# A change to a kernel

A Trainium2 kernel in raw Bass for eight cores. Each change is traced through the code before it is run; then its result is given, and at the end why.

## The inputs

From the reference program:

~~~python
kernel_name = 'mk_adaln_attn_ffn_d1_seqx_r4_9bdb05'
~~~

The reference program's inputs, by name, type and shape, before any split over the cores:

~~~text
x: float32 [4, 512, 512]
cond_2048: float32 [4, 512]
L0_cond_W_ih: float32 [512, 1536]
L0_cond_W_hh: float32 [512, 1536]
L0_cond_b_ih: float32 [1536]
L0_cond_b_hh: float32 [1536]
L0_attn_w_q_a: float32 [512, 384]
L0_attn_q_a_ln: float32 [384]
L0_attn_w_q_b: float32 [384, 3072]
L0_attn_w_kv_a: float32 [512, 192]
L0_attn_kv_a_ln: float32 [128]
L0_attn_w_kv_b: float32 [128, 4096]
L0_attn_w_out: float32 [2048, 512]
L0_cond2_rms_weight: float32 [512]
L0_cond2_Wk: float32 [512, 512]
L0_cond2_Wo: float32 [512, 512]
L0_cond2_ln_gamma: float32 [512]
L0_cond2_ln_beta: float32 [512]
L0_ffn_W_up: float32 [2048, 512]
L0_ffn_W_gate: float32 [2048, 512]
L0_ffn_W_down: float32 [512, 2048]
~~~

## The kernel

This version passes the check below. Parts that the changes do not touch are left out, as marked.

~~~python
from contextlib import ExitStack
import concourse.bass as bass
import numpy as np
from concourse import mybir
F32 = mybir.dt.float32
F16 = mybir.dt.float16
BF16 = mybir.dt.bfloat16
ACT = mybir.ActivationFunctionType
ALU = mybir.AluOpType
AX_X = mybir.AxisListType.X
NCORES = 8
P = 128
B, T, D = 4, 512, 512
HALVES = NCORES // B
C = D // P
NT = T // P
NH = 16
QL, KL = 384, 128
DN, DR, DV = 128, 64, 128
# ... lines 20 to 22 left out
TO = T // HALVES
NO = TO // P
NBLK, BLK = 8, T // 8
QSCALE = float(1.0 / np.sqrt(DN + DR))
RMS_EPS = 1e-6
TERN_EPS = 1e-8
UP = 64.0
# ... lines 30 to 36 left out
HALF_P = P // 2
WIDTHS = (P, HALF_P)
TILES = [(0, P)] + [(start, HALF_P) for start in range(P, T, HALF_P)]
UNITS = [(q, tuple(range(h, h + P // width))) for q, (_, width) in enumerate(TILES) for h in range(0, NH, P // width)]
NU = len(UNITS)
FIRST = [next(g for g, unit in enumerate(UNITS) if unit[0] == q) for q in range(len(TILES))]
FIRST_UNIT = {P: 13, HALF_P: 12}
LATENT = {P: dict(q=(1, 2, 3), kv=(4, 5), keep_q=3, keep_kv=5, squares=(4, 6), keys=7, sums=(7, 8), mean=8, diagonal=9,
                  spread=11, scale=11, parts=12, rows=13),
          HALF_P: dict(q=(1, 1, 2), kv=(2, 3), keep_q=2, keep_kv=3, squares=(3, 4), keys=5, sums=(7, 7), mean=7,
                       diagonal=8, spread=10, scale=10, parts=11, rows=12)}
PACE = {P: 3, HALF_P: 6}
PHASES = {P: dict(project_rope=1, project=1, copy_q=1, rotate=2, scores_latent=6, scores_rope=6, row_max=6, exponent=7,
                  normalise=7, turn_probs=9, copy_probs=9, values=11, copy_o=11, output=14),
          HALF_P: dict(project_rope=1, project=1, copy_q=1, rotate=1, scores_latent=4, scores_rope=5, row_max=5,
                       exponent=6, normalise=6, turn_probs=8, copy_probs=8, values=12, copy_o=12, output=15)}
SPLIT_PHASES = dict(low_q=2, low_probs=9)
SPLIT = len(TILES) - 2
# ... lines 55 to 63 stand in the diff
def flat(x):
    return x.rearrange("p a b -> p (a b)")
def rope_leads(g):
    return len(UNITS[g][1]) > 1 or UNITS[g][1][0] % 2 == 0
def ropes_until(g):
    return sum(rope_leads(i) for i in range(g + 1))
def background():
    parts = {}
    at = 0
    for g, (q, _) in enumerate(UNITS[:FIRST[-1]]):
        pace = TILES[q][1]
        if g == FIRST[q]:
            at = max(at, sum(TILES[q]) + FIRST_UNIT[pace])
        before_last = q == len(TILES) - 2
        phases = {**PHASES[pace], **(SPLIT_PHASES if before_last else AT_END[pace].get(FIRST[q + 1] - g, {}))}
        for name, phase in phases.items():
            parts.setdefault(at + phase, []).append((name, g))
        if g + 1 in FIRST:
            parts.setdefault(at + phases["output"], []).append(("add_attention", g))
            parts.setdefault(at + phases["output"] + 1, []).append(("sum_blocks", g))
        at += PACE[pace]
    late = {part for step, names in parts.items() if step >= T for part in names}
    assert late == {(name, FIRST[-1] - 1) for name in ("values", "copy_o", "output", "add_attention", "sum_blocks")}
    return {step: names for step, names in parts.items() if step < T}
def key_chunks(q):
    end = sum(TILES[q])
    return [(k, min(P, end - k * P)) for k in range((end + P - 1) // P)]
def build(nc, a):
    tern_scratch = nc.dram_tensor("tern_scratch", [3, P, C * F], F16, kind="Internal").ap()
    with ExitStack() as ctx:
        def sem(name):
            return ctx.enter_context(nc.semaphore(name))
        def sb(stack, name, shape, dt=F32):
            return stack.enter_context(nc.sbuf_tensor(name, shape, dt))
        bank = [ctx.enter_context(nc.psum_tensor(f"bank{i}", [P, 512], F32)) for i in range(8)]
        ident = sb(ctx, "ident", [P, P])
# ... lines 100 to 102 left out
        x1_t = sb(ctx, "x1_t", [P, C, T])
# ... lines 104 to 111 left out
        with ExitStack() as st:
            recurrence_and_attention(nc, a, tern_scratch, sem, lambda *r: sb(st, *r), bank, ident, ones, minus_half,
                                     x1_t, block_parts, w_scale, late, tern, ld_tern, mix_w, small, ld_small)
        with ExitStack() as st:
            mixing_and_expert(nc, a, sem, lambda *r: sb(st, *r), bank, ident, ones, minus_half, x1_t, block_parts, w_scale,
                              tern, ld_tern, mix_w, small, ld_small)
def recurrence_and_attention(nc, a, tern_scratch, sem, sb, bank, ident, ones, minus_half, x1_t, block_parts, w_scale, late,
# ... lines 119 to 128 left out
    wqk = wqk_mem[:].bitcast(F16).rearrange("p (h s n) -> p h s n", h=NH, s=2)
# ... lines 130 to 144 left out
    prob, prob_t = (fold_flat[:, i * 2 * T:(i + 1) * 2 * T].rearrange("p (s n) -> p s n", s=2) for i in range(2))
# ... lines 146 to 157 left out
    kv_rows = x_t[:, 2].rearrange("p (k n) -> p k n", k=NT)
# ... lines 159 to 163 left out
    rope = sb("rope", [P, T])
    rope_q = sb("rope_q", [P, 2, T])
# ... lines 166 to 177 left out
    q_t = sb("q_t", [P, 2, P])
    q_rot = sb("q_rot", [P, 2, P])
    split_q = flat(q_t[:]).bitcast(F16).rearrange("p (i s n) -> p i s n", i=2, s=2)
    split_prob = flat(prob_t).bitcast(F16).rearrange("p (i s n) -> p i s n", i=2, s=2)
    split_kv = raw[:, 0].bitcast(F16).rearrange("p (s n) -> p s n", s=2)
    split_rows = raw[:, 1].bitcast(F16).rearrange("p (s k n) -> p s k n", s=2, k=NT)
    negmax = sb("negmax", [P, 2])
# ... lines 185 to 190 stand in the diff
        return n_bank if g > FIRST[-1] and (g - FIRST[-1]) % 2 else s_bank
    ld_whh = [sem(f"ld_whh{c}") for c in range(C)]
    ld_wih = [sem(f"ld_wih{c}") for c in range(C)]
    ld_x = [sem("ld_x_first"), sem("ld_x_rest")]
    ld_const = sem("ld_const")
    ld_att = sem("ld_att")
    ld_lat_w = [sem("ld_w_qa"), sem("ld_w_kva")]
# ... lines 198 to 214 left out
    keys_high, keys_low, q_low, probs_low = sem("keys_high"), sem("keys_low"), sem("q_low"), sem("probs_low")
# ... lines 216 to 228 left out
    tr_mm, pt_done, pv_mm, o_done, y_mm, x1_done = (sem("tr_mm"), sem("pt_done"), sem("pv_mm"), sem("o_done"),
                                                    sem("y_mm"), sem("x1_done"))
    GI_STEP = 2
    N_GI = 2 * GC * (NT - 1)
# ... lines 233 to 239 left out
    START = {start + width: q for q, (start, width) in enumerate(TILES[:-1])}
    def latent_at(t):
        for end, q in START.items():
            phases = LATENT[TILES[q][1]]
# ... lines 244 to 247 left out
    def vector_has_work(t):
# ... lines 249 to 251 left out
        head, k = divmod(t - FOLD_STEP, FOLD_PACE)
        if 0 <= head < NH and (k != 1 or head % 2 == 0):
            return True
        _, r, phases = latent_at(t)
        return r is not None and r in [phases[name] for name in ("keep_q", "keep_kv", "mean", "diagonal", "scale", "parts")]
# ... lines 257 to 268 left out
    with nc.Block() as block:
        @block.sync
        def _(sp):
# ... lines 272 to 312 left out
            sp.wait_ge(r_and_s, 2 * T)
            sp.wait_ge(n_put, T)
            sp.wait_ge(rz_put, T)
# ... lines 316 to 318 left out
        def _(pe):
# ... lines 320 to 338 left out
            def fold_vo(head, half):
                if half == 0 and head == 0:
                    pe.wait_ge(gi_kept, GC * (NT - 1))
                elif half == 0:
                    pe.wait_ge(vo_out, head)
                cols = slice(half * D // 2, half * D // 2 + D // 2)
# ... lines 345 to 373 left out
            def latent_q(q, m):
                start, width = TILES[q]
                if m == 0:
# ... lines 377 to 382 left out
                    elif q > SPLIT:
                        pe.wait_ge(q_low, FIRST[q] - SPLIT_UNIT)
                    else:
                        pe.wait_ge(q_copied, FIRST[q])
# ... lines 387 to 393 left out
            def latent_kv(q, i):
                start, width = TILES[q]
                if i == 0 and q > 0:
                    pe.wait_ge(rot_done, FIRST[q])
# ... lines 398 to 404 left out
            def square_sums(q, half):
                width = TILES[q][1]
                pe.wait_ge(sq_done, 2 * q + 1 + half)
                if half == 0:
                    if q > 0:
                        pe.wait_ge(o_done, FIRST[q])
# ... lines 411 to 430 left out
            def value_rows(q):
                start, width = TILES[q]
                pe.wait_ge(lat_done, 4 * q + 1)
                if q > SPLIT:
                    pe.wait_ge(probs_low, FIRST[q] - SPLIT_UNIT)
                elif q > 0:
                    pe.wait_ge(pt_done, FIRST[q])
                first, end = start // P * P, start + width
                pe.transpose(turn_bank[0:end - first, 0:P], kv_t[:, first:end], ident[:]).then_inc(kvr_mm, 1)
            def project_rope(g):
                q, heads = UNITS[g]
                width = TILES[q][1]
                if g == FIRST[q]:
                    pe.wait_ge(krot_done, q + 1)
                    pe.wait_ge(qlat_parts, q + 1)
                    if q == 0:
                        pe.wait_ge(rope_out, NH // 2)
                else:
                    pe.wait_ge(rot_done, g)
                for i in range(max(len(heads) // 2, 1)):
                    for m in range(QC):
                        for n, (w, part) in enumerate(PRODUCTS):
                            mm = pe.matmul(rope_bank[:, i * width:i * width + width],
                                           w_rope[:, heads[0] // 2 + i, w, m * P:m * P + P], q_parts[:, part, m, 0:width],
                                           start=(m == 0 and n == 0), stop=(m == QC - 1 and n == 2))
                mm.then_inc(rope_mm, 1)
# ... lines 457 to 470 stand in the diff
            def scores_latent(g):
                q, _ = UNITS[g]
                start, width = TILES[q]
                end = start + width
                if q >= SPLIT:
                    pe.wait_ge(q_low, g - SPLIT_UNIT + 1)
                    if g == FIRST[q]:
                        pe.wait_ge(keys_low, 2 * (q - SPLIT) + 3)
                else:
                    pe.wait_ge(q_copied, g + 1)
                if g > FIRST[-1]:
                    pe.wait_ge(exp_done, g - 1)
                elif g > 0:
                    pe.wait_ge(exp_done, g)
                if q >= SPLIT:
                    for n, (w, part) in enumerate(PRODUCTS):
                        pe.matmul(score_bank(g)[:, 0:end], split_q[:, g % 2, w], split_kv[:, part, 0:end],
                                  start=(n == 0), stop=False, skip_group_check=True)
                    return
                pe.matmul(score_bank(g)[:, 0:end], q_t[:, g % 2], kv_t[:, 0:end], start=True, stop=False,
                          skip_group_check=True)
            def scores_rope(g):
                q, _ = UNITS[g]
                start, width = TILES[q]
                end, mask = start + width, sum(w for w in WIDTHS if w > width)
                pe.wait_ge(rot_done, g + 1)
                pe.matmul(score_bank(g)[:, start:end], ident_bf[:], causal[:, mask:mask + width], start=False, stop=False,
                          skip_group_check=True)
                pe.matmul(score_bank(g)[:, 0:end], q_rot[:, g % 2], k_rot[:, 0:end], start=False, stop=True,
                          skip_group_check=True).then_inc(s_mm, 1)
            def turn_probs(g):
                q, _ = UNITS[g]
                pe.wait_ge(norm_done, g + 1)
                if g == FIRST[q]:
                    if q >= SPLIT:
                        pe.wait_ge(keys_low, 2 * (q - SPLIT) + 4)
                    else:
                        pe.wait_ge(kvr_done, q + 1)
                if g == NU - 1:
                    pe.wait_ge(exp_done, g)
                elif g > SPLIT_UNIT:
                    pe.wait_ge(probs_low, g - SPLIT_UNIT)
                elif g > 0:
                    pe.wait_ge(pt_done, g)
                for k, rows in key_chunks(q):
                    tr = pe.transpose(turned_bank(g)[0:rows, k * P:k * P + P], prob[:, g % 2, k * P:k * P + rows], ident[:])
                tr.then_inc(tr_mm, 1)
            def values(g):
                q, _ = UNITS[g]
                if q >= SPLIT:
                    pe.wait_ge(probs_low, g - SPLIT_UNIT + 1)
                else:
                    pe.wait_ge(pt_done, g + 1)
                if g == FIRST[q]:
                    pe.wait_ge(lat_done, 4 * q + 4)
                else:
                    pe.wait_ge(o_done, g)
# ... lines 528 to 533 stand in the diff
                                           stop=(k == len(chunks) - 1 and n == 2))
                    mm.then_inc(pv_mm, 1)
                    return
                for k, rows in chunks:
                    mm = pe.matmul(o_bank[:, 0:P], kv_rows[0:rows, k, :], prob_t[0:rows, g % 2, k * P:k * P + P],
                                   start=(k == 0), stop=(k == len(chunks) - 1))
                mm.then_inc(pv_mm, 1)
            def output(g):
                q, heads = UNITS[g]
                width = TILES[q][1]
                pe.wait_ge(o_done, g + 1)
                if g == FIRST[q] and q > 0:
                    pe.wait_ge(x1_done, q)
                for i, head in enumerate(heads):
                    for c in range(C):
                        for n, (w, part) in enumerate(PRODUCTS):
                            mm = pe.matmul(y_bank[:, c * width:c * width + width], wvo[:, head, w, c * P:c * P + P],
                                           o_parts[:, g % 2, part, i * width:i * width + width],
                                           start=(head == 0 and c == 0 and n == 0),
                                           stop=(head == NH - 1 and c == C - 1 and n == 2), skip_group_check=True)
                mm.then_inc(y_mm, 1)
# ... lines 555 to 557 left out
            def between(t):
# ... lines 559 to 561 left out
                if 0 <= head < NH:
                    if k == 0:
                        fold_qk(head)
                    elif k < 3:
# ... lines 566 to 569 left out
                q, r, phases = latent_at(t)
                if r is not None:
                    for m in range(QC):
                        if r == phases["q"][m]:
                            latent_q(q, m)
                    for i in range(2):
                        if r == phases["kv"][i]:
                            latent_kv(q, i)
                    if r == phases["keys"]:
                        spread_keys(q)
                    for i in range(2):
                        if r == phases["sums"][i]:
                            square_sums(q, i)
                    if r == phases["spread"]:
                        spread_rms(q)
                    if r == phases["rows"]:
                        value_rows(q)
                for name, g in parts_at.get(t, ()):
                    if name == "output":
                        output(g)
                    elif name == "values":
                        values(g)
                    elif name == "turn_probs":
                        turn_probs(g)
                    elif name == "scores_latent":
                        scores_latent(g)
                    elif name == "scores_rope":
                        scores_rope(g)
                    elif name == "project":
                        project(g)
                    elif name == "project_rope" and rope_leads(g):
                        project_rope(g)
            busy = set(range(GI_STEP, GI_STEP + N_GI))
            busy.update(FOLD_STEP + FOLD_PACE * head + k for head in range(NH) for k in range(3))
            for at, parts in parts_at.items():
# ... lines 605 to 611 stand in the diff
            for c in range(C):
                pe.wait_ge(ld_wih[c], 16)
                for g, out in enumerate((q_bank, y_bank, s_bank)):
                    for k in range(C):
                        m = g * C + k
                        mm = pe.matmul(out[:, k * P:k * P + P], w_ih[:, c, m * P:m * P + P], x_t[:, c, 0:P],
                                       start=(c == 0 and k == 0), stop=(c == C - 1), skip_group_check=True)
# ... lines 619 to 623 left out
            for t in range(T):
                between(t)
                if t not in busy:
                    if t > 0:
                        pe.wait_ge(turned, 3 * t)
                    stay_warm(rz_bank[0:1, 2 * P:4 * P], w_high[:, 0, 0:2 * P], WARM)
                step(t)
            last = len(TILES) - 1
# ... lines 632 to 673 stand in the diff
        def _(act):
            def split_high(c):
                act.wait_ge(ld_whh[c], 16)
                act.activation(w_high[:, c], w_raw[:, c], ACT.Copy).then_inc(w_split[0], 1)
            def split_low(c):
                act.wait_ge(w_split[1], c + 1)
                act.activation(w_low[:, c], w_raw[:, c], ACT.Copy, scale=LOW).then_inc(w_split[2], 1)
            def keep_gate_input(i):
                tile, m = divmod(i, GC)
                act.wait_ge(gi_mm, GATES + i - GC + 1)
                act.activation(gate_in[:, m, tile * P:tile * P + P], (rope_bank, s_bank)[i % 2][:, 0:P], ACT.Identity,
                               scale=UP * (2 if m >= 2 * C else 1), bias=in_bias[:, m:m + 1]).then_inc(gi_kept, 1)
            def step(t):
                act.wait_ge(r_pre, t + 1)
                act.activation(n_coef[:, :, 3], pre[:, 0], ACT.Tanh, scale=0.5 / UP).then_inc(r_and_s, 1)
                act.wait_ge(z_pre, t + 1)
                act.activation(h_coef[:, :, 2], pre[:, 1], ACT.Tanh, scale=-0.5 / UP).then_inc(z_gate, 1)
                act.wait_ge(n_pre, t + 1)
                act.activation(h_arg[:, :, 1:4:2], n_sum[:, :, 5].unsqueeze(2).to_broadcast([P, C, 2]), ACT.Tanh,
                               scale=0.5 / UP).then_inc(n_gate, 1)
                if t + 1 < T:
                    put_rz(t + 1)
            def keep_state(t):
                act.wait_ge(h_done, 2 * t + 3)
                if t + 1 < T:
                    act.activation(h_arg[:, :, 0:3:2], h_full[:, :, 4].unsqueeze(2).to_broadcast([P, C, 2]), ACT.Copy,
                                   scale=1.0 / UP).then_inc(h_put, 1)
                    put_n(t + 1)
                act.wait_ge(h_low, t + 2)
                act.activation(hist[:, :, :, t].rearrange("p s c -> p c s"), h_parts[:, :, 4:6], ACT.Copy
                               ).then_inc(h_kept, 1)
            def put_n(t):
                act.activation(n_terms[:, :, 5], gate_in[:, 2 * C:, t], ACT.Copy).then_inc(n_put, 1)
            def put_rz(t):
                act.activation(turn_cells[:, :, 0], gi_cells[:, :, t], ACT.Copy).then_inc(rz_put, 1)
# ... lines 709 to 713 left out
            def split_latent_weights(i):
                c = i % C
                act.wait_ge(ld_lat_w[i // C], 16)
                if i < C:
                    act.activation(w_qa[:, 0, c], qa_raw[:, c], ACT.Copy, scale=UP).then_inc(lat_w_high, 1)
                else:
                    act.activation(w_kva[:, 0, c], kva_raw[:, c], ACT.Copy, scale=UP).then_inc(lat_w_high, 1)
            def squares(q, i):
# ... lines 722 to 725 left out
                ms = slice(0, QC) if i == 0 else slice(QC, QC + 1)
                act.activation(lat_sq[:, ms, 0:width], lat_raw[:, ms, 0:width], ACT.Square).then_inc(sq_done, 1)
            def keep_keys(q):
                start, width = TILES[q]
                act.wait_ge(dup_mm, q + 1)
                act.activation(k_rot[:, start:start + width], rope_bank[:, 2 * P:2 * P + width], ACT.Copy
                               ).then_inc(krot_done, 1)
            def keep_value_rows(q):
                rows = key_chunks(q)[-1][1]
                act.wait_ge(kvr_mm, q + 1)
                if q > 0:
                    act.wait_ge(pv_mm, FIRST[q])
                if q >= SPLIT:
                    act.activation(split_rows[0:rows, 0, NT - 1, :], turn_bank[0:rows, 0:P], ACT.Copy
                                   ).then_inc(keys_high, 1)
                    return
                act.activation(kv_rows[0:rows, TILES[q][0] // P, :], turn_bank[0:rows, 0:P], ACT.Copy
                               ).then_inc(kvr_done, 1)
            def copy_q(g):
                act.wait_ge(proj_mm, g + 1)
# ... lines 746 to 752 stand in the diff
                act.wait_ge(max_done, g + 1)
                if g >= 2:
                    act.wait_ge(tr_mm, g - 1)
                act.activation(prob[:, g % 2, 0:end], score_bank(g)[:, 0:end], ACT.Exp, bias=negmax[:, g % 2:g % 2 + 1],
                               accum_out=row_sum[:, g % 2:g % 2 + 1]).then_inc(exp_done, 1)
            def keys_before(i):
                act.wait_ge(tern_done, 2 * NPIECE)
                act.wait_ge((lat_done, kvr_done)[i], (4 * SPLIT, SPLIT)[i])
                if i == 0:
                    act.activation(split_kv[:, 0, 0:SPLIT_KEYS], kv_t[:, 0:SPLIT_KEYS], ACT.Copy).then_inc(keys_high, 1)
                else:
                    act.activation(split_rows[:, 0, 0:SPLIT_KEYS // P], kv_rows[:, 0:SPLIT_KEYS // P], ACT.Copy
                                   ).then_inc(keys_high, 1)
            def new_keys(q):
                start, width = TILES[q]
                act.activation(split_kv[:, 0, start:start + width], kv_t[:, start:start + width], ACT.Copy
                               ).then_inc(keys_high, 1)
            def query_high(q):
                width = TILES[q][1]
                act.wait_ge(lat_done, 4 * q + 4)
                act.activation(q_parts[:, 0, :, 0:width], q_lat[:, :, 0:width], ACT.Copy).then_inc(qlat_high, 1)
            def output_high(g):
                act.wait_ge(pv_mm, g + 1)
                if g >= 2:
                    act.wait_ge(y_mm, g - 1)
                act.activation(o_parts[:, g % 2, 0], o_bank[:, 0:P], ACT.Copy).then_inc(o_high, 1)
            def copy_probs(g):
                chunks = key_chunks(UNITS[g][0])
                act.wait_ge(tr_mm, g + 1)
                if g >= 2:
                    act.wait_ge(pv_mm, g - 1)
# ... lines 784 to 789 stand in the diff
                    k, rows = part
                    cp = act.activation(out[0:rows, k * P:k * P + P], turn_bank[0:rows, k * P:k * P + P], ACT.Copy)
                cp.then_inc(pt_done, 1)
            def between(t):
                if 0 <= (k := t - GI_STEP) < N_GI and k % 2 == 1:
                    keep_gate_input(GC + k // 2)
                head, k = divmod(t - FOLD_STEP, FOLD_PACE)
                if 0 <= head < NH:
                    if k == 0:
# ... lines 799 to 801 left out
                        act.activation(wqk[:, head, 0], q_bank[:, 0:QL], ACT.Copy, scale=UP).then_inc(qk_high, 1)
                    elif k == 1 and head % 2 == 0:
                        pair = head // 2
                        act.wait_ge(ld_rope[pair % 2], pair // 2 * 16 + 16)
                        act.activation(w_rope[:, pair, 0], w_rope_in[:, pair % 2], ACT.Copy, scale=UP
                                       ).then_inc(rope_high, 1)
                    elif k == 2:
                        act.wait_ge(vo_mm, head + 1)
                        act.activation(wvo[:, head, 0], rope_bank[:], ACT.Copy, scale=UP).then_inc(vo_high, 1)
# ... lines 811 to 815 left out
                if 0 <= i < 2 * C and k == 0:
                    act.wait_ge(ld_mix, 16 * (i + 1))
                    act.activation(mix_w[i // C][:, i % C, 0], mix_in, ACT.Copy, scale=UP).then_inc(mix_high, 1)
                if 0 <= t - SPLIT_STEP < 2:
                    keys_before(t - SPLIT_STEP)
                q, r, phases = latent_at(t)
                if r is not None:
                    for i in range(2):
                        if r == phases["squares"][i]:
                            squares(q, i)
                    if r == phases["keys"]:
                        keep_keys(q)
                    if r == phases["parts"]:
# ... lines 829 to 833 left out
                for name, g in parts_at.get(t, ()):
                    if name == "copy_o":
                        output_high(g)
                    elif name == "copy_probs":
                        copy_probs(g)
                    elif name == "exponent":
                        exponent(g)
                    elif name == "copy_q":
                        copy_q(g)
# ... lines 843 to 849 left out
            act.activation(n_terms[:, :, 0], state_bias[:, 2 * C:], ACT.Copy, scale=UP)
            act.wait_ge(bias_step, 4)
            act.wait_ge(gi_mm, 1)
            for m in range(C):
                kept = act.activation(gate_in[:, m, 0:P], q_bank[:, m * P:m * P + P], ACT.Identity, scale=UP,
                                      bias=in_bias[:, m:m + 1])
            kept.then_inc(gi_first, 1)
            act.activation(h_arg[:, :, 0:3:2], h0[:].unsqueeze(2).to_broadcast([P, C, 2]), ACT.Copy).then_inc(h_put, 1)
# ... lines 858 to 860 left out
            for t in range(T):
# ... lines 862 to 864 left out
            last = len(TILES) - 1
            output_high(FIRST[-1] - 1)
            for i in range(2):
                squares(last, i)
            keep_keys(last)
            query_high(last)
            new_keys(last)
# ... lines 872 to 886 stand in the diff
            act.wait_ge(blocks_summed, NBLK)
            act.activation(block_parts[:, 0], block_t[:], ACT.Copy).then_inc(blocks_high, 1)
        @block.vector
        def _(dve):
            def split_rest(c):
                dve.wait_ge(w_split[0], c + 1)
                dve.tensor_tensor(w_raw[:, c], w_raw[:, c], w_high[:, c], ALU.subtract).then_inc(w_split[1], 1)
            def keep_first_inputs(g, bank):
                cells = slice(g * C, g * C + C)
                return dve.scalar_tensor_tensor(
                    gate_in[:, cells, 0:P], bank[:].rearrange("p (k n) -> p k n", k=C), UP * (2 if g == 2 else 1),
                    in_bias[:, cells].unsqueeze(2).to_broadcast([P, C, P]), ALU.mult, ALU.add)
            def step(t):
# ... lines 900 to 904 left out
                dve.transpose(turn[:, 0, :, 1:33], rz_bank[:, 0:P]).then_inc(turned, 1)
                dve.transpose(turn[:, 1, 0:C // 2, 1:33], rz_bank[:, P:P + HALF_P]).then_inc(turned, 1)
                gate(0, r_pre)
                dve.transpose(turn[:, 1, C // 2:, 1:33], rz_bank[:, P + HALF_P:2 * P]).then_inc(turned, 1)
# ... lines 909 to 919 left out
                dve.tensor_tensor(h_parts[:, :, 4], h_full[:, :, 4], h_parts[:, :, 5], ALU.subtract).then_inc(h_low, 1)
            def keep_latents(q, i):
                start, width = TILES[q]
                dve.wait_ge(lat_mm, 2 * q + (0 if i == 0 else 1) + 1)
                if i == 0:
                    dve.tensor_scalar(lat_raw[:, 0:QC, 0:width],
                                      q_bank[:, 0:QL].rearrange("p (m n) -> p m n", m=QC)[:, :, 0:width],
                                      1.0 / (UP * UP), None, ALU.mult).then_inc(raw_done, 1)
# ... lines 928 to 942 left out
            def mean_squares(q):
                rows = TILES[q][1]
# ... lines 945 to 962 left out
            def query_low(q):
                width = TILES[q][1]
                dve.wait_ge(qlat_high, q + 1)
                dve.tensor_tensor(q_parts[:, 1, :, 0:width], q_lat[:, :, 0:width], q_parts[:, 0, :, 0:width],
                                  ALU.subtract).then_inc(qlat_parts, 1)
            def rotate(g):
                q, heads = UNITS[g]
                start, width = TILES[q]
                dve.wait_ge(rope_mm, ropes_until(g))
                if g >= 2:
                    dve.wait_ge(s_mm, g - 1)
                for i, head in enumerate(heads):
                    rows = slice(head % 2 * DR, head % 2 * DR + DR)
                    for j in range(2):
                        mul = dve.tensor_tensor(q_rot[j * DR:j * DR + DR, g % 2, i * width:i * width + width],
                                                rope_bank[rows, i // 2 * width:i // 2 * width + width],
                                                rope_q[rows, j, start:start + width], ALU.mult)
                mul.then_inc(rot_done, 1)
            def low_keys_before(i):
# ... lines 982 to 987 left out
                dve.tensor_tensor(out, whole, high, ALU.subtract).then_inc(keys_low, 1)
            def low_new_keys(q):
                start, width = TILES[q]
                dve.wait_ge(keys_high, 2 * (q - SPLIT) + 3)
                dve.tensor_tensor(split_kv[:, 1, start:start + width], kv_t[:, start:start + width],
                                  split_kv[:, 0, start:start + width], ALU.subtract).then_inc(keys_low, 1)
            def low_new_rows(q):
                rows = key_chunks(q)[-1][1]
                dve.wait_ge(keys_high, 2 * (q - SPLIT) + 4)
                dve.tensor_tensor(split_rows[0:rows, 1, NT - 1, :], turn_bank[0:rows, 0:P],
# ... lines 998 to 1006 stand in the diff
                low = dve.tensor_tensor(split_prob[:, g % 2, 1, 0:whole], turned_bank(g)[:, 0:whole],
                                        split_prob[:, g % 2, 0, 0:whole], ALU.subtract)
                if rows < P:
                    low = dve.tensor_tensor(split_prob[0:rows, g % 2, 1, k * P:k * P + P],
                                            turn_bank[0:rows, k * P:k * P + P],
                                            split_prob[0:rows, g % 2, 0, k * P:k * P + P], ALU.subtract)
                low.then_inc(probs_low, 1)
            def row_max(g):
                end = sum(TILES[UNITS[g][0]])
                dve.wait_ge(s_mm, g + 1)
                dve.tensor_reduce(negmax[:, g % 2:g % 2 + 1], score_bank(g)[:, 0:end], AX_X, ALU.max, negate=True
                                  ).then_inc(max_done, 1)
            def normalise(g):
                end = sum(TILES[UNITS[g][0]])
# ... lines 1021 to 1023 left out
                dve.tensor_scalar(prob[:, g % 2, 0:end], prob[:, g % 2, 0:end], row_inv[:, g % 2:g % 2 + 1], None,
                                  ALU.mult).then_inc(norm_done, 1)
            def copy_o(g):
                dve.wait_ge(o_high, g + 1)
                dve.tensor_tensor(o_parts[:, g % 2, 1], o_bank[:, 0:P], o_parts[:, g % 2, 0], ALU.subtract
                                  ).then_inc(o_done, 1)
            def add_attention(q):
                start, width = TILES[q]
                dve.wait_ge(y_mm, FIRST[q + 1] if q + 1 < len(TILES) else NU)
                dve.scalar_tensor_tensor(x1_t[:, :, start:start + width],
                                         y_bank[:, 0:C * width].rearrange("p (c n) -> p c n", c=C), 1.0 / UP,
                                         x1_t[:, :, start:start + width], ALU.mult, ALU.add).then_inc(x1_done, 1)
            def ternary(j):
                if j > 0:
                    i, half = divmod(j - 1, 2)
                    at = slice(half * HALF_TW, half * HALF_TW + HALF_TW)
                    w = i // (NPIECE // 3)
                    if half == 0 and i >= 2:
                        dve.wait_ge(tern_stored, 16 * (i - 1))
                    dve.wait_ge(below_done, j)
                    dve.scalar_tensor_tensor(tern_piece[i % 2][:, at], raw[:, i % 2, at], limits[:, 0, w:w + 1],
                                             below[(j - 1) % 2], ALU.is_gt, ALU.subtract).then_inc(tern_done, 1)
                if j < 2 * NPIECE:
                    i, half = divmod(j, 2)
# ... lines 1048 to 1057 left out
            def sum_blocks(q):
                start, width = TILES[q]
                dve.wait_ge(x1_done, q + 1)
                for n in range(NBLK):
                    if start < n * BLK + BLK <= start + width:
                        dve.tensor_reduce(block_t[:, :, n:n + 1], x1_t[:, :, n * BLK:n * BLK + BLK], AX_X, ALU.add
                                          ).then_inc(blocks_summed, 1)
            def between(t):
                head, k = divmod(t - FOLD_STEP, FOLD_PACE)
                if 0 <= head < NH:
                    if k == 0:
                        dve.wait_ge(qk_high, head + 1)
                        dve.scalar_tensor_tensor(wqk[:, head, 1], q_bank[:, 0:QL], UP, wqk[:, head, 0], ALU.mult,
                                                 ALU.subtract).then_inc(qk_out, 1)
                    elif k == 1 and head % 2 == 0:
                        pair = head // 2
                        dve.wait_ge(rope_high, pair + 1)
                        dve.scalar_tensor_tensor(w_rope[:, pair, 1], w_rope_in[:, pair % 2], UP, w_rope[:, pair, 0],
                                                 ALU.mult, ALU.subtract).then_inc(rope_out, 1)
                    elif k == 2:
                        dve.wait_ge(vo_high, head + 1)
                        dve.scalar_tensor_tensor(wvo[:, head, 1], rope_bank[:], UP, wvo[:, head, 0], ALU.mult,
                                                 ALU.subtract).then_inc(vo_out, 1)
# ... lines 1081 to 1095 left out
                if 0 <= i < 2 * C and k in (1, 2):
                    cols = slice((k - 1) * D // 2, k * D // 2)
# ... lines 1098 to 1103 left out
                q, r, phases = latent_at(t)
# ... lines 1105 to 1122 left out
                for name, g in parts_at.get(t, ()):
# ... lines 1124 to 1133 left out
                    elif name == "rotate":
                        rotate(g)
                    elif name == "add_attention":
                        add_attention(UNITS[g][0])
                    elif name == "sum_blocks":
                        sum_blocks(UNITS[g][0])
            for x, value in ((n_coef[:, :, 0], 0.0), (n_coef[:, :, 1:3], 1.0), (n_coef[:, :, 4:6], 1.0), (n_bank[:], 0.0),
                             (h_coef[:, :, 0], 0.0), (h_coef[:, :, 1], -1.0), (h_coef[:, :, 3], 1.0),
                             (h_coef[:, :, 4], UP / 2), (h_coef[:, :, 5], 1.0), (h_coef[:, :, 6], 1.0 / LOW),
                             (h_coef[:, :, 7], 0.0), (h_parts[:], 0.0), (rz_bank[:], 0.0)):
# ... lines 1144 to 1151 left out
            for cells in (slice(0, 2 * C), slice(2 * C, GC)):
                dve.tensor_scalar(in_bias[:, cells], in_bias[:, cells], UP, None, ALU.mult).then_inc(bias_step, 1)
            dve.wait_ge(cleared, 1)
            dve.tensor_scalar(h_parts[:, :, 6], h0[:], UP / LOW, None, ALU.mult)
            dve.tensor_scalar(h_parts[:, :, 5], h0[:], UP, None, ALU.mult).then_inc(h_done, 1)
            dve.wait_ge(h_done, 1)
            dve.scalar_tensor_tensor(h_parts[:, :, 4], h0[:], UP, h_parts[:, :, 5], ALU.mult, ALU.subtract
# ... lines 1159 to 1165 left out
                kept = keep_first_inputs(g, out)
            kept.then_inc(gi_first, 1)
            for t in range(T):
                step(t)
                between(t)
            last = len(TILES) - 1
            copy_o(FIRST[-1] - 1)
# ... lines 1173 to 1199 stand in the diff
            add_attention(last)
            sum_blocks(last)
            dve.wait_ge(blocks_high, 1)
            dve.tensor_tensor(block_parts[:, 1], block_t[:], block_parts[:, 0], ALU.subtract)
        @block.gpsimd
        def _(pool):
            def load_raw(i, k):
# ... lines 1207 to 1214 left out
            def roots(q):
                rows = TILES[q][1]
                pool.wait_ge(ms_done, 2 * q + 2)
                pool.tensor_tensor(rms[0:rows], rms[0:rows], minus_half[0:rows, 0:1].to_broadcast([rows, 2]), ALU.pow
# ... lines 1219 to 1237 left out
def mixing_and_expert(nc, a, sem, sb, bank, ident, ones, minus_half, x1_t, block_parts, w_scale, tern, ld_tern, mix_w,
# ... lines 1239 to 1279 left out
    with nc.Block() as block:
# ... lines 1281 to 1287 left out
        def _(pe):
# ... lines 1289 to 1327 left out
            def expand(e):
                up, gate = bank[4 + 2 * (e % 2)], bank[5 + 2 * (e % 2)]
                for w, weights, out in ((0, up_w, up), (1, gate_w, gate)):
                    if e == 0:
                        pe.wait_ge(ld_tern[w], 16)
                    for half, part in enumerate((x_hi, x_lo)):
                        for c in range(C):
                            if e == 0 and w == 0:
                                pe.wait_ge((xhi_done, xlo_done)[half], c + 1)
# ... lines 1337 to 1339 left out
            def contract(e):
                for half, part in enumerate((h_hi, h_lo)):
                    pe.wait_ge((hhi_done, hlo_done)[half], e + 1)
# ... lines 1343 to 1357 left out
        def _(act):
            act.wait_ge(keys_mm, 1)
            act.activation(key_terms[:, :, 0, :], keys_bank[:, 0:C * NBLK].rearrange("p (c n) -> p c n", c=C), ACT.Square,
                           scale=1.0 / UP).then_inc(key_sq, 1)
            act.wait_ge(proj_mm, 1)
            act.activation(flat(proj_t[:]), proj_bank[:, 0:C * NBLK], ACT.Copy, scale=1.0 / UP).then_inc(proj_copied, 1)
# ... lines 1364 to 1371 left out
            for e in range(FT):
# ... lines 1373 to 1380 left out
                act.activation(h_hi[:, e % 2, :], hid[:, e % 2, :], ACT.Copy).then_inc(hhi_done, 1)
        @block.vector
        def _(dve):
# ... lines 1384 to 1429 left out
            for q in range(NO):
                dve.tensor_scalar(rstd_diag[:, q], ident[:], rstd[:, q:q + 1], None, ALU.mult).then_inc(diag_done, 1)
# ... lines 1432 to 1437 left out
            for c in range(C):
                dve.wait_ge(xhi_done, c + 1)
                dve.scalar_tensor_tensor(x_lo[:, c, :], xc[:, c, :], beta_t[:, c:c + 1], x_hi[:, c, :], ALU.add,
                                         ALU.subtract).then_inc(xlo_done, 1)
# ... lines 1442 to 1461 left out
def _tables():
    eye = np.eye(P, dtype=np.float32)
    half = np.arange(P) % DR
# ... lines 1465 to 1478 left out
def kernel(x, cond_2048, L0_cond_W_ih, L0_cond_W_hh, L0_cond_b_ih, L0_cond_b_hh, L0_attn_w_q_a, L0_attn_q_a_ln,
# ... lines 1480 to 1490 left out
    def gate_cols(w):
        rows = w.shape[0]
# ... lines 1493 to 1495 left out
    def state_cols(w):
        rows = w.shape[0]
# ... lines 1498 to 1528 left out
    def own(core):
        b, half = divmod(core, HALVES)
# ... lines 1531 to 1544 left out
~~~

## The check

Each version is built for the chip and then run in the instruction-level simulator with its race detector on. The run must end, and the outputs must be finite and agree with the reference within bounds. A version can fail by a data race, a semaphore race, a deadlock, NaN or inf, wrong values, a read of memory that it has not written, or a refusal by the build. The simulator fills memory that was never written with NaN and refuses most reads of bytes that still belong to an earlier tile.

## Change 1, to the kernel above

~~~diff
--- before.py
+++ after.py
@@ -55,9 +55,9 @@
 SPLIT_UNIT = FIRST[SPLIT]
 SPLIT_KEYS = TILES[SPLIT][0]
 SPLIT_STEP = SPLIT_KEYS + HALF_P - 1
-AT_END = {P: {}, HALF_P: {2: dict(output=14), 1: dict(values=14, copy_o=14, output=17)}}
+AT_END = {P: {}, HALF_P: {2: dict(output=14), 1: dict(values=14, copy_o=14, output=16)}}
 WARM = 4
-WARM_LATENTS = (14, 6)
+WARM_LATENTS = (8, 6)
 WARM_DRAIN = 8
 WARM_MIX = (4, 24, 8, 6)
 HALF_TW = TW // 2
@@ -185,6 +185,8 @@
     row_sum = sb("row_sum", [P, 2])
     row_inv = sb("row_inv", [P, 2])
     rz_bank, n_bank, y_bank, q_bank, s_bank, turn_bank, rope_bank, o_bank = bank
+    def q_out(g):
+        return rz_bank if g > FIRST[-1] and (g - FIRST[-1]) % 2 else q_bank
     def turned_bank(g):
         return score_bank(g - 1) if g == NU - 1 else turn_bank
     def score_bank(g):
@@ -457,14 +459,16 @@
             def project(g):
                 q, heads = UNITS[g]
                 width = TILES[q][1]
-                if g > FIRST[q] and q >= SPLIT:
+                if g > FIRST[-1]:
+                    pe.wait_ge(q_low, g - 1 - SPLIT_UNIT)
+                elif g > FIRST[q] and q >= SPLIT:
                     pe.wait_ge(q_low, g - SPLIT_UNIT)
                 elif g > FIRST[q]:
                     pe.wait_ge(q_copied, g)
                 for i, head in enumerate(heads):
                     for m in range(QC):
                         for n, (w, part) in enumerate(PRODUCTS):
-                            mm = pe.matmul(q_bank[:, i * width:i * width + width], wqk[:, head, w, m * P:m * P + P],
+                            mm = pe.matmul(q_out(g)[:, i * width:i * width + width], wqk[:, head, w, m * P:m * P + P],
                                            q_parts[:, part, m, 0:width], start=(m == 0 and n == 0),
                                            stop=(m == QC - 1 and n == 2))
                 mm.then_inc(proj_mm, 1)
@@ -528,6 +532,8 @@
                 chunks = key_chunks(q)
                 if q >= SPLIT:
                     for k, rows in chunks:
+                        if g == NU - 1 and k == NT // 2:
+                            pe.wait_ge(probs_low, g - SPLIT_UNIT + 2)
                         for n, (w, part) in enumerate(PRODUCTS):
                             mm = pe.matmul(o_bank[:, 0:P], split_rows[0:rows, w, k, :],
                                            split_prob[0:rows, g % 2, part, k * P:k * P + P], start=(k == 0 and n == 0),
@@ -605,7 +611,9 @@
                 if any(name in ("project", "scores_latent", "scores_rope", "values", "output") for name, _ in parts):
                     busy.add(at)
             for end in START:
-                busy.update(range(end + 1, end + LATENT[TILES[START[end]][1]]["kv"][1] + 1))
+                phases = LATENT[TILES[START[end]][1]]
+                busy.update(range(end + 1, end + phases["kv"][1] + 1))
+                busy.update(end + r for r in (*phases["sums"], phases["spread"]))
             pe.wait_ge(cleared, 1)
             pe.wait_ge(filled, 2)
             pe.wait_ge(ld_x[0], 16)
@@ -632,42 +640,40 @@
             def warm(count):
                 stay_warm(rz_bank[0:1, 0:2 * P], wqk[:, 0, 0, 0:2 * P], count)
             pe.wait_ge(turned, 3 * T)
-            values(FIRST[-1] - 1)
             for m in range(QC):
                 latent_q(last, m)
+            values(FIRST[-1] - 1)
             for i in range(2):
                 latent_kv(last, i)
-            output(FIRST[-1] - 1)
             spread_keys(last)
             for half in range(2):
                 square_sums(last, half)
+            output(FIRST[-1] - 1)
             warm(WARM_LATENTS[0])
             spread_rms(last)
             warm(WARM_LATENTS[1])
             value_rows(last)
             first = FIRST[-1]
-            def projections(g):
-                if rope_leads(g):
-                    project_rope(g)
-                project(g)
-            projections(first)
+            project_rope(first)
+            project(first)
+            project(first + 1)
+            project_rope(first + 1)
             for v in range(first, NU):
                 scores_latent(v)
                 scores_rope(v)
                 if v >= first + 2:
                     values(v - 2)
-                if v + 1 < NU:
-                    projections(v + 1)
-                    if v >= first + 1:
-                        turn_probs(v - 1)
-                    if v >= first + 2:
-                        output(v - 2)
-            turn_probs(NU - 2)
-            output(NU - 3)
+                if v + 2 < NU:
+                    project_rope(v + 2)
+                    project(v + 2)
+                if first + 1 <= v:
+                    turn_probs(v - 1)
+                if v >= first + 2:
+                    output(v - 2)
             turn_probs(NU - 1)
             values(NU - 2)
+            output(NU - 2)
             values(NU - 1)
-            output(NU - 2)
             output(NU - 1)
             warm(WARM_DRAIN)
         @block.scalar
@@ -746,7 +752,7 @@
                 if g >= 2:
                     act.wait_ge(s_mm, g - 1)
                 split = UNITS[g][0] >= SPLIT
-                act.activation(split_q[:, g % 2, 0] if split else q_t[:, g % 2], q_bank[:, 0:P], ACT.Copy,
+                act.activation(split_q[:, g % 2, 0] if split else q_t[:, g % 2], q_out(g)[:, 0:P], ACT.Copy,
                                scale=QSCALE / UP).then_inc(q_copied, 1)
             def exponent(g):
                 end = sum(TILES[UNITS[g][0]])
@@ -784,6 +790,10 @@
                 whole = [k for k, rows in chunks if rows == P]
                 part = chunks[-1] if chunks[-1][1] < P else None
                 out = split_prob[:, g % 2, 0] if UNITS[g][0] >= SPLIT else prob_t[:, g % 2]
+                if g == NU - 1:
+                    for half in (slice(0, T // 2), slice(T // 2, T)):
+                        act.activation(out[:, half], turned_bank(g)[:, half], ACT.Copy).then_inc(pt_done, 1)
+                    return
                 if whole:
                     cp = act.activation(out[:, 0:len(whole) * P], turned_bank(g)[:, 0:len(whole) * P], ACT.Copy)
                 if part:
@@ -872,15 +882,15 @@
             keep_value_rows(last)
             first = FIRST[-1]
             copy_q(first)
+            copy_q(first + 1)
             for v in range(first, NU):
-                if v + 1 < NU:
-                    if v >= first + 2:
-                        output_high(v - 2)
-                    copy_q(v + 1)
+                if v >= first + 2:
+                    output_high(v - 2)
+                if v + 2 < NU:
+                    copy_q(v + 2)
                 exponent(v)
                 if v >= first + 1:
                     copy_probs(v - 1)
-            output_high(NU - 3)
             copy_probs(NU - 1)
             output_high(NU - 2)
             output_high(NU - 1)
@@ -998,9 +1008,16 @@
                                   split_rows[0:rows, 0, NT - 1, :], ALU.subtract).then_inc(keys_low, 1)
             def low_q(g):
                 dve.wait_ge(q_copied, g + 1)
-                dve.scalar_tensor_tensor(split_q[:, g % 2, 1], q_bank[:, 0:P], QSCALE / UP, split_q[:, g % 2, 0], ALU.mult,
-                                         ALU.subtract).then_inc(q_low, 1)
+                dve.scalar_tensor_tensor(split_q[:, g % 2, 1], q_out(g)[:, 0:P], QSCALE / UP, split_q[:, g % 2, 0],
+                                         ALU.mult, ALU.subtract).then_inc(q_low, 1)
             def low_probs(g):
+                if g == NU - 1:
+                    for half in range(2):
+                        cols = slice(half * T // 2, half * T // 2 + T // 2)
+                        dve.wait_ge(pt_done, g + 1 + half)
+                        dve.tensor_tensor(split_prob[:, g % 2, 1, cols], turned_bank(g)[:, cols],
+                                          split_prob[:, g % 2, 0, cols], ALU.subtract).then_inc(probs_low, 1)
+                    return
                 dve.wait_ge(pt_done, g + 1)
                 chunks = key_chunks(UNITS[g][0])
                 whole, (k, rows) = sum(rows == P for _, rows in chunks) * P, chunks[-1]
@@ -1173,27 +1190,29 @@
             for i in range(3):
                 keep_latents(last, i)
             mean_squares(last)
-            add_attention(last - 1)
             rms_on_diagonal(last)
             scale_latents(last)
             query_low(last)
             low_new_keys(last)
             low_new_rows(last)
-            sum_blocks(last - 1)
             first = FIRST[-1]
             rotate(first)
             low_q(first)
+            rotate(first + 1)
+            low_q(first + 1)
+            add_attention(last - 1)
             for v in range(first, NU):
                 row_max(v)
-                if v + 1 < NU:
-                    if v >= first + 2:
-                        copy_o(v - 2)
-                    rotate(v + 1)
-                    low_q(v + 1)
+                if v >= first + 2:
+                    copy_o(v - 2)
+                if v + 2 < NU:
+                    rotate(v + 2)
+                    low_q(v + 2)
                 normalise(v)
                 if v >= first + 1:
                     low_probs(v - 1)
-            copy_o(NU - 3)
+                if v == first:
+                    sum_blocks(last - 1)
             low_probs(NU - 1)
             copy_o(NU - 2)
             copy_o(NU - 1)
~~~

### Trace

1. The diff, hunk by hunk.
 - `AT_END` output phase goes from 17 to 16, and `WARM_LATENTS` changes.
 - `q_out(g)` is new: `rz_bank` for odd offsets past `FIRST[-1]`, else `q_bank`.
 - `project` gets a looser `q_low` wait and writes `q_out`.
 - `values` gets a mid-chain `probs_low` wait for the last unit.
 - `busy` gains the `sums` and `spread` steps.
 - The PE tail is reordered, with projections two units ahead.
 - `copy_q` and `low_q` read `q_out`.
 - `copy_probs` and `low_probs` of the last unit run in two halves, with two increments each of `pt_done` and `probs_low`.
 - The ACT and DVE tails are reordered; `add_attention(last - 1)` and `sum_blocks(last - 1)` move later.

2. Constants. `TILES` is one tile of 128 and six of 64. `UNITS` is 16 + 6*8 = 64, and `FIRST` = [0,16,24,32,40,48,56]. `SPLIT` = 5, `SPLIT_UNIT` = 48, and the tail covers units 56 to 63. `rope_leads` is true for all of these because each has two heads.

3. `AT_END`: does the earlier output break an order? For the last unit of a half tile, values and copy_o stay at phase 14 and output is at 16. `add_attention` follows at 16 and `sum_blocks` at 17. The next tile's first output is at least 6 + 15 steps after the same origin, so it stays later and still waits for `x1_done`. In one step PE runs `between(t)` before `step(t)`, and DVE runs `step(t)` before `between(t)`, so the `y_mm` wait can be met. The assert on `late` concerns unit 55, which uses `SPLIT_PHASES`; it is untouched.

4. `busy`: a busy step skips `pe.wait_ge(turned, 3 * t)` together with the warm matmuls it guards. The body of PE `step` is left out; other steps were already busy without that wait.

5. Start of the PE tail. `latent_q(6)` waits `q_low` >= 56-48 = 8, which is low_q(55). `values(55)` waits `probs_low` >= 8 and `o_done` >= 55. `square_sums(6, 0)` waits `o_done` >= 56. That comes from DVE `copy_o(55)`, after ACT `output_high(55)`, after `pv_mm` 56 from `values(55)`, now earlier on PE. `output(55)` after the sums waits the same 56. There is no cycle.

6. `rz_bank` as a projection target: who used it last? DVE transposes read it, and `pe.wait_ge(turned, 3 * T)` precedes. The tail's warm matmuls are on PE itself. project(57) waits `q_low` >= 57-1-48 = 8. project(59) waits >= 10, so low_q(57), the last reader of that bank, is done. project(58) waits >= 9, which is low_q(56) for `q_bank`. project(63) waits >= 14, which is low_q(61). ACT's `copy_q` of the same unit precedes each `low_q` through `q_copied`. The two-bank rotation is sound. The closing `warm(WARM_DRAIN)` comes long after low_q(63), on which scores_latent(63) waits.

7. First trip. PE issues rope 56, project 56, project 57, then rope 57, which waits `rot_done` >= 57. DVE rotate(56) needs `rope_mm` from rope 56 only. copy_q(57) waits `s_mm` >= 56, and unit 55 has been scored. `add_attention(5)` waits `y_mm` >= 56, already issued. At v=56: scores(56) has `q_low` >= 9 and `exp_done` >= 56. rope 58 waits `rot_done` >= 58, from rotate(57) before the loop. ACT copy_q(58) waits `proj_mm` >= 59 and `s_mm` >= 57. exponent(56) waits `max_done` 57, and DVE normalise(56) follows low_q(58). Each is already provided for.

8. Middle trip v=58. scores_latent(58) waits `q_low` >= 11 and `exp_done` >= 57. values(56) waits `probs_low` >= 9 from low_probs(56), issued by DVE at v=57. project(60) waits `q_low` >= 11. turn_probs(57) waits `norm_done` 58 and `probs_low` >= 9. output(56) waits `o_done` 57 and `x1_done` >= 6; `add_attention(5)` supplies the sixth. ACT output_high(56) then feeds DVE copy_o(56). `split_q` and `q_rot` slots are reused only under `s_mm` >= g-1, and PE scores issue and complete in program order. No deadlock appears.

9. Last trips. At v=63 PE does scores(63), values(61), turn_probs(62) and output(61). Then turn_probs(63) waits `norm_done` 64 and `exp_done` >= 63 and writes `score_bank(62)`. 62-56 = 6 is even, so that is `s_bank`, and its last reader, exponent(62), is done. values(62) waits `probs_low` >= 15. output(62) waits `o_done` 63 from DVE copy_o(62). That follows low_probs(63), which needs only copy_probs(63): `tr_mm` 64 and `pv_mm` >= 62. The chain closes.

10. Split counts. `pt_done` reaches 63 after unit 62, then 64 and 65; DVE waits `g + 1 + half` = 64, 65. `probs_low` goes 15, 16, 17; values(63) starts at 16 and waits 63-48+2 = 17 at k = 2. Chunks 0 and 1 use columns 0:256 and chunks 2 and 3 use 256:512, so SBUF data and counts agree. The one producer per semaphore leaves no ambiguity.

11. Do the halves share a PSUM bank between engines? ACT runs
`act.activation(out[:, half], turned_bank(g)[:, half], ACT.Copy).then_inc(pt_done, 1)`
for columns 0:256 and then at once for 256:512. DVE runs `dve.wait_ge(pt_done, g + 1 + half)` and then reads `turned_bank(g)[:, cols]`. When the first ACT half completes (64), DVE starts reading `s_bank` columns 0:256 on all 128 partitions. ACT's second half reads `s_bank` columns 256:512, and no wait on ACT stands between its two halves. Both are 256-column reads, so they overlap. The bank is one 2 KiB buffer of 512 fp32. The Trainium skill's PSUM page says ScalarE and VectorE reading one bank and quadrant at once raise `PSUM_COLLISION`, disjoint columns and read against read included. The previous version made DVE wait for the whole ACT copy.

12. Other shared-bank pairs. `copy_q` and `low_q` remain ordered by `q_copied`; `row_max` and `exponent` by `max_done`; `output_high` and `copy_o` by `o_high`. PE's `values` writes into `o_bank` wait `o_done`, and `project_rope` writes wait `rot_done`. Only step 11 is open.

13. `sum_blocks(5)` waits `x1_done` >= 6, from `add_attention(5)` earlier on DVE; ACT's `blocks_summed` wait comes at the end. New operands are legal: fp32 PSUM reads, and one PSUM input per VectorE instruction.

14. Weighing. Semaphore counts, slot reuse and liveness all trace clean, and no wrong value is visible. The one fault is the unordered ACT and DVE access to `s_bank` in the last unit's halves. It is nearly certain to overlap in time. The doubt is whether the check counts two reads as a conflict. The forecast is a PSUM bank conflict there, with a pass as the close alternative.

Verdict before the run: it fails with a data race (chance of passing: 46 in 100).

### Result

The version failed with a data race.

~~~text
PsumBankConflict: PSUM bank conflict (core 0): DVE READ(bank4) and the earlier Activation READ(bank4) both use PSUM bank 4, partitions 0-31, and nothing orders them: the earlier instruction is Activation instruction #4055 and engine DVE is only synchronized with Activation instructions through #4054.
Prior Instruction I-47457 : ACT Activation out=[dt.float16@fold_in_set+3328:[[4608, 128], [1, 256]]] in=[dt.float32@bank4_set+256:[[512, 128], [1, 256]], 0, 1, 0] func=ActivationFunctionType.Copy  update:S[pt_done]++1
Current Instruction I-57920 : DVE TensorTensor wait:S[pt_done]>=64 out=[dt.float16@fold_in_set+3584:[[4608, 128], [1, 256]]] in=[dt.float32@bank4_set:[[512, 128], [1, 256]], dt.float16@fold_in_set+3072:[[4608, 128], [1, 256]]] op=AluOpType.subtract  update:S[probs_low]++1
~~~

## Trying a fix

Step 11 found it: DVE's wait for `pt_done` >= 64 admits its bank4 read beside Activation #4055, the second half-copy at +256. The first `low_probs` half must wait for 65; that orders both reads and keeps both halves and their `probs_low` counts.

~~~diff
--- before.py
+++ after.py
@@ -1015,5 +1015,5 @@
                     for half in range(2):
                         cols = slice(half * T // 2, half * T // 2 + T // 2)
-                        dve.wait_ge(pt_done, g + 1 + half)
+                        dve.wait_ge(pt_done, g + 2)
                         dve.tensor_tensor(split_prob[:, g % 2, 1, cols], turned_bank(g)[:, cols],
                                           split_prob[:, g % 2, 0, cols], ALU.subtract).then_inc(probs_low, 1)
~~~

With `g` = 63 both DVE halves wait for 65, which only the second ACT copy supplies, so no ACT read of `s_bank` remains open. ACT needs nothing from DVE between its copies, so no cycle arises. `probs_low` still reaches 16 and 17 for `values(63)`. The remaining risk is a later fault in the drained tail that this conflict hid; the other bank pairs there trace as ordered. Chance of passing: 92 in 100.

The patched version passed the check.

The run confirms that making both DVE halves wait for 65 closes the conflict and that no later fault shows in the checked run; the patched version was not run on a chip. This is a cure: the two engines' reads of the bank are now ordered. It gives up the overlap of DVE's first half with ACT's second copy, and keeps the split copies and the mid-chain wait in `values(63)`.

## Why change 1 failed

The rule is on the Trainium skill's PSUM page: two engines on one bank and quadrant at once conflict, reads against reads and disjoint columns included. Before the change, one ACT copy of all the columns and one DVE wait for it covered the bank.

The page measured ScalarE-read with VectorE-read raising the error with mostly wrong data, so a run on a chip would be at risk when the reads overlap (not run).

The trace in hindsight. The forecast of the change was right. Step 11 decided it: same lines, same `s_bank`, and the same count 64 that the message prints. One phrase in step 5 is false if it means that the change moved the call earlier: "from `values(55)`, now earlier on PE". It formerly came first in the tail and now follows `latent_q`; it still precedes `square_sums`, so the finding stands. The other recounted figures hold, among them `probs_low` 16 and 17 and project(63) waiting 14. Step 12 is too broad for the first unit of a tile: `values(56)` waits `lat_done` rather than `o_done`, and `project_rope(56)` waits `krot_done` and `qlat_parts` rather than `rot_done`. Step 7's "only" leaves out the wait of `rotate(56)` for `s_mm` >= 55, which is already met there. Step 4 rested on the left-out body of PE `step`, as it said. The result settles step 14's doubt: the checker counts two reads as a conflict, and it objects to missing order, so overlap in time need not be shown. The patched version passed, so the check found no second fault behind this one.

To carry over. When one engine's PSUM read is split into parts so another engine can start after the first part, check whether the parts lie in one bank and quadrant: ScalarE and VectorE reads of disjoint columns there still need an order, or else separate banks or quadrants.
